# A change to a kernel

A Trainium2 kernel in raw Bass. Each change is traced through the code before it is run; then its result is given, and at the end why.

## The inputs

The reference program's inputs, by name, type and shape:

~~~text
x: float32 [4, 256, 64, 64]
L0_conv_W_in: float32 [32, 128]
L0_conv_W_x: float32 [64, 34]
L0_conv_W_dt: float32 [2, 64]
L0_conv_b_dt: float32 [64]
L0_conv_A_logs: float32 [64, 16]
L0_conv_Ds: float32 [64]
L0_conv_W_out: float32 [64, 32]
L0_conv_gn_w: float32 [256]
L0_conv_gn_b: float32 [256]
L1_conv_cv1_conv0_w: float32 [128, 256, 3, 3]
L1_conv_cv1_conv0_b: float32 [128]
L1_conv_cv1_offx_w: float32 [6, 256, 3, 3]
L1_conv_cv1_offx_b: float32 [6]
L1_conv_cv1_dscx_w: float32 [128, 256, 3]
L1_conv_cv1_dscx_b: float32 [128]
L1_conv_cv1_gnx_g: float32 [128]
L1_conv_cv1_gnx_b: float32 [128]
L1_conv_cv1_offy_w: float32 [6, 256, 3, 3]
L1_conv_cv1_offy_b: float32 [6]
L1_conv_cv1_dscy_w: float32 [128, 256, 3]
L1_conv_cv1_dscy_b: float32 [128]
L1_conv_cv1_gny_g: float32 [128]
L1_conv_cv1_gny_b: float32 [128]
L1_conv_cv1_fuse_w: float32 [128, 384]
L1_conv_cv1_fuse_b: float32 [128]
L1_conv_cv2_conv0_w: float32 [256, 128, 3, 3]
L1_conv_cv2_conv0_b: float32 [256]
L1_conv_cv2_offx_w: float32 [6, 128, 3, 3]
L1_conv_cv2_offx_b: float32 [6]
L1_conv_cv2_dscx_w: float32 [256, 128, 3]
L1_conv_cv2_dscx_b: float32 [256]
L1_conv_cv2_gnx_g: float32 [256]
L1_conv_cv2_gnx_b: float32 [256]
L1_conv_cv2_offy_w: float32 [6, 128, 3, 3]
L1_conv_cv2_offy_b: float32 [6]
L1_conv_cv2_dscy_w: float32 [256, 128, 3]
L1_conv_cv2_dscy_b: float32 [256]
L1_conv_cv2_gny_g: float32 [256]
L1_conv_cv2_gny_b: float32 [256]
L1_conv_cv2_fuse_w: float32 [256, 768]
L1_conv_cv2_fuse_b: float32 [256]
~~~

## The kernel

This version passes the check below. Parts that the changes do not touch are left out, as marked.

~~~python
import math
import concourse.bass as bass
from concourse import mybir
from contextlib import ExitStack
def two_layer_program(nc, w, out):
    F32 = mybir.dt.float32
    ALU = mybir.AluOpType
    ACT = mybir.ActivationFunctionType
    P = 128
    IMAGES, CH, H, W = 4, 256, 64, 64
    CC = CH // P
    QUADS, TOK = 4, 8
    TILE = 256
    TROWS = TILE // W
    TILES = H * W // TILE
    WIDE = 2 * TILE
    HALVES = 2
    GROUPS = 8
# ... lines 19 to 21 left out
    ARENA = 31744
# ... lines 23 to 28 left out
    with ctx:
        def sb(name, shape, dt=F32):
            return ctx.enter_context(nc.sbuf_tensor(name, shape, dt))
# ... lines 32 to 35 left out
        w_in_x = sb("w_in_x", [P, HALVES, P])
        w_in_z = sb("w_in_z", [P, HALVES, P])
        w_dts = sb("w_dts", [P, HALVES, 2 * QUADS])
        w_dt = sb("w_dt", [2 * QUADS, HALVES, P])
        w_bc = sb("w_bc", [P, HALVES, P])
        w_out = sb("w_out", [P, HALVES, P])
        w_flip = sb("w_flip", [P, HALVES, P])
        w_cb = sb("w_cb", [P, HALVES, P])
        half32 = sb("half32", [P, P])
        eye = sb("eye", [P, P])
        gather = sb("gather", [P, GPH, 32])
        w_spread = sb("w_spread", [P, GPH, P])
        copy_b = sb("copy_b", [P, P])
        copy_c = sb("copy_c", [P, P])
        a_neg = sb("a_neg", [P, GROUPS])
        ds = sb("ds", [P, HALVES])
        skip = sb("skip", [P, HALVES, P])
        bdt2 = sb("bdt2", [P, HALVES])
        gn0 = sb("gn0", [P, 2, CC])
        same64 = sb("same64", [P, P])
        img = sb("img", [P, CC, H + 2, W + 2])
        xt = sb("xt", [P, 2, CC, TILE])
        th = sb("th", [P, RB * W])
        wx = sb("wx", [P, 4224])
        c1_off = sb("c1_off", [P, CC, 3, 96])
        c2_off = sb("c2_off", [P, 3, 96])
        c2_dsc = sb("c2_dsc", [P, 6, 2 * P])
        pick = sb("pick", [P, 4, P])
        same4 = sb("same4", [P, P])
        v1 = sb("v1", [P, 8])
        v2 = sb("v2", [P, 16])
        off_b = sb("off_b", [4, 2])
        st1 = sb("st1", [P, 4, BLOCKS, 6])
        st0 = sb("st0", [P, CC, TILES, 6])
        gns = sb("gns", [P, 8, 4])
# ... lines 71 to 77 stand in the diff
            n = 1
            for d in shape:
                n *= d
            o = cursor[0] if at is None else at
            cursor[0] = o + n
            assert cursor[0] <= ARENA, cursor[0]
            names = "abcd"[:len(shape)]
# ... lines 85 to 89 left out
        per_tile = carve(2, 4, HALVES * WIDE)
        u, delta, du = [per_tile[:, :, n, :].rearrange("p k (h n) -> p k h n", h=HALVES) for n in range(3)]
        sp_e, yg = [per_tile[:, k, 3, :].rearrange("p (h n) -> p h n", h=HALVES) for k in range(2)]
        S = carve(2, BLKS, WIDE)
        bc = carve(WIDE)
        Y = carve(2, WIDE)
        z = carve(HALVES, WIDE)
        prod = yg[:, 1, :]
        g = carve(2, BLKS, WIDE)
        delta_s = carve(BY_DMA, WIDE)
        du_s = carve(BLKS, WIDE)
        brep = carve(BLKS, WIDE)
        crep = carve(2, BLKS, WIDE)
        gz = carve(2, HALVES, WIDE)
        sp_u = carve(HALVES, WIDE, at=ARENA - HALVES * WIDE)
        dt8 = sp_u[:, 0, :]
# ... lines 106 to 134 left out
        assert 4 * HALVES * WIDE <= PH * PW and cursor[0] <= PH * PW
# ... lines 136 to 146 left out
        p_misc = ps("p_misc", [P, 512])
# ... lines 148 to 150 left out
        a_exp = sem("a_exp")
        x_in = [sem("x_in0"), sem("x_in1")]
        misc_full = sem("misc_full")
        misc_free = sem("misc_free")
# ... lines 155 to 169 left out
        soft_vec = sem("soft_vec")
# ... lines 171 to 210 left out
        relu2_ok = sem("relu2_ok")
        f2_mm = sem("f2_mm")
        h2_ok = sem("h2_ok")
        res_ok = sem("res_ok")
        w1_in = sem("w1_in")
        w2_in = sem("w2_in")
        xv = w["x"].rearrange("b (c p) h w -> b p c (h w)", p=P)
# ... lines 218 to 231 stand in the diff
        D8 = 8
        KEPT = 16 * (BLKS + BY_DMA)
        PAIRS = TILES // 2
        XROWS = 2 * RB
        XPARTS = H // XROWS * CC
        class Tile:
            def __init__(self, base, k, buf, first=False, last=False):
                self.base, self.k, self.buf, self.first, self.last = base, k, buf, first, last
                self.misc = LEAD if first else LEAD - 1
                self.soft = 0
            def at(self, per_tile, more):
                return self.base * per_tile + (self.k * per_tile + more)
        def walk(eng, image, tile_steps):
            base = image * TILES
            for k in range(2):
                tile_steps(Tile(base, k, k, first=k == 0), k)
            with eng.Fori(1, PAIRS - 1) as tp:
                for k in range(2):
                    tile_steps(Tile(image * TILES + tp * 2, k, k), tp * 2 + k)
            for k in range(2):
                tile_steps(Tile(base, TILES - 2 + k, k, last=k == 1), TILES - 2 + k)
# ... lines 253 to 265 left out
        def rows(rb, shift):
            return slice(rb * RB + shift, rb * RB + shift + RB) if isinstance(rb, int) else bass.ds(rb * RB + shift, RB)
        def rows9(rb, shift):
            at = rb * RB + shift
            return slice(at, at + RB + 1) if isinstance(rb, int) else bass.ds(at, RB + 1)
        def rows10(rb):
            return slice(rb * RB, rb * RB + RB + 2) if isinstance(rb, int) else bass.ds(rb * RB, RB + 2)
        def stat(c, rb):
            return st1[:, c, rb, :] if isinstance(rb, int) else st1[:, c, bass.ds(rb, 1), :]
        def cols(rb):
            return slice(rb * PIX, rb * PIX + PIX) if isinstance(rb, int) else bass.ds(rb * PIX, PIX)
        def grid(a):
            return a.rearrange("p (h w) -> p h w", w=W)
        WEIGHTS = ((a_neg, "A_logs"), (w_in_x, "W_in_x"), (w_in_z, "W_in_z"), (w_dts, "W_dts"), (w_dt, "W_dt"),
                   (w_bc, "W_BC"), (w_out, "W_out"), (w_flip, "W_flip"), (ds, "Ds"), (bdt2, "b_dt"), (w_cb, "W_CB"), (half32, "half32"), (eye, "ident"), (gather, "gather"), (w_spread, "spread"),
# ... lines 281 to 286 left out
        def _(sp):
            for t, name in WEIGHTS:
                sp.dma_start(t[:], w[name]).then_inc(weights, 16)
            def load(image, t, k, images=xpair):
                at = t * TILE
                px = slice(at, at + TILE) if isinstance(t, int) else bass.ds(at, TILE)
# ... lines 293 to 297 left out
            def spread(n, dst, buf, gi, first, end, landed):
                rows = scr[n, buf, gi // GPH, D8 * (gi % GPH):D8 * (gi % GPH) + D8, first:end, :]
                sp.dma_start(dst.rearrange("p q c -> p (q c)"),
                             rows.rearrange("d q c -> d (q c)").unsqueeze(0).broadcast_to(
                                 (P // D8, D8, (end - first) * WIDE))).then_inc(landed, 16)
# ... lines 303 to 327 left out
            def tile_steps(T, t, image):
                nb = 1 - T.buf
                for gi in range(GROUPS):
                    if gi == 0 and not (isinstance(t, int) and t >= TILES - 2):
                        sp.wait_ge(misc_full, T.at(PER, (2 * PER if T.first else PER + 10) + LEAD))
                        load(image, t + 2, T.buf)
                    if gi < 6 or not T.last:
# ... lines 335 to 339 left out
                        if turn:
                            sp.wait_ge(delta_ok, T.at(1, 2))
                            keep_both(nb)
# ... lines 343 to 349 left out
            def one_image(image, nxt):
                first_spreads(Tile(image * TILES, 0, 0))
                walk(sp, image, lambda T, t: tile_steps(T, t, image))
                sp.dma_start(wx[:, 0:3840], w["block1"][:, 0:3840]).then_inc(w1_in, 16)
                sp.wait_ge(w_ready, image * (TILES * GROUPS * BLKS) + TILES * GROUPS * BLKS)
# ... lines 355 to 367 left out
                if nxt:
                    lead(Tile(image * TILES, TILES, 0))
                for k in range(2):
                    sp.wait_ge(stored[k], image * (8 * BLOCKS) + (8 * BLOCKS + 16))
                sp.sem_inc(img_free, 1)
# ... lines 373 to 379 left out
        def _(pool):
            for t in (img, th):
                nc.gpsimd.memset(t[:], 0.0).then_inc(cleared, 1)
            def weigh_c(T, buf, gi, more, q):
                if more == 0 and q == 3:
                    pool.wait_ge(misc_free, T.at(PER, (LEAD if T.first else LEAD - 1) + 1))
                if q:
                    pool.wait_ge(chain, T.at(CPER * GROUPS, CPER * more + BOTH[q]))
                else:
                    pool.wait_ge(outer, T.at(GROUPS, more + 1))
                nc.gpsimd.tensor_tensor(S[:, gi % 2, q, :], S[:, gi % 2, q, :], crep[:, buf, q, :],
                                        ALU.mult).then_inc(w_ready, 1)
            def products(T, gi, more, b_free):
                for q in range(BLKS):
                    if q % 2 == 0:
                        pool.wait_ge(du_in[q // 2], T.at(16 * GROUPS, 16 * more + 16))
                    if b_free is not None:
                        pool.wait_ge(misc_free, T.at(PER, b_free + q))
                    nc.gpsimd.tensor_tensor(g[:, gi % 2, q, :], du_s[:, q, :], brep[:, q, :],
                                            ALU.mult).then_inc(g_done, 1)
            def tile_steps(T, t):
                for gi in range(GROUPS):
                    if gi > 0:
                        weigh_c(T, T.buf, gi - 1, gi - 1, 0)
# ... lines 404 to 415 stand in the diff
            def mix_weights(image, rows, outer_sum, even, part):
                n = image * 6 + 3 * part
                tt = nc.gpsimd.tensor_tensor
                tt(outer_sum[:], rows[:, :, 0, :], rows[:, :, 2, :], add).then_inc(mixed_w, 1)
                pool.wait_ge(mixed_w, n + 1)
                tt(even[:], outer_sum[:], rows[:, :, 1, :], add).then_inc(mixed_w, 1)
                tt(rows[:, :, 1, :], outer_sum[:], rows[:, :, 1, :], sub).then_inc(mixed_w, 1)
                pool.wait_ge(mixed_w, n + 3)
            def mix_columns(src, dst, rb, done):
# ... lines 425 to 427 left out
                for j, (x, y, op) in enumerate(((a, c, sub), (b, c, add), (c, b, sub), (b, d, sub))):
# ... lines 429 to 452 left out
            with pool.Fori(0, IMAGES) as image:
                products(Tile(image * TILES, 0, 0), 0, 0, 10)
                walk(pool, image, tile_steps)
                weigh_c(Tile(image * TILES, TILES, 0), 1, GROUPS - 1, -1, 0)
                layer1(image)
        @block.tensor
        def _(pe):
            mm = nc.tensor.matmul
            QS = [slice(32 * q, 32 * q + 32) for q in range(QUADS)]
            def misc(T):
                pe.wait_ge(misc_free, T.at(PER, T.misc + 1))
                T.misc += 1
            def inner(T, buf, h):
                misc(T)
                mm(p_misc[:], w_in_x[:, h, :], xt[:, buf, :, :], start=True, stop=True).then_inc(misc_full, 1)
            def gates(T, buf, h):
                misc(T)
                i = mm(p_misc[:], w_in_z[:, h, :], xt[:, buf, :, :], start=True, stop=True)
                i.then_inc(misc_full, 1)
            def step_sizes(T, buf):
                misc(T)
                for h in range(HALVES):
                    i = mm(p_misc[0:8, :], w_dts[:, h, :], u[:, buf, h, :], start=h == 0, stop=h == 1)
                i.then_inc(misc_full, 1)
# ... lines 477 to 482 stand in the diff
                    i = mm(p_misc[:], w_bc[:, h, :], u[:, buf, h, :], start=h == 0, stop=h == 1)
                i.then_inc(misc_full, 1)
            def c_and_b(T, buf):
                misc(T)
                for h in range(HALVES):
                    i = mm(p_misc[:], w_cb[:, h, :], u[:, buf, h, :], start=h == 0, stop=h == 1)
                i.then_inc(misc_full, 1)
            def sum_states(T):
                misc(T)
                mm(p_misc[:], half32[:], prod, start=True, stop=True).then_inc(misc_full, 1)
            def repeat(T, wt, q):
                misc(T)
                mm(p_misc[:], wt[QS[q], :], bc[QS[q], :], start=True, stop=True).then_inc(misc_full, 1)
            def spread_delta(T, buf, gi, more, q, lead=False):
                if not lead:
                    pe.wait_ge(outer, T.at(GROUPS, more))
                mm(dec[:, q, :], w_spread[QS[q], gi % GPH, :], delta[QS[q], buf, gi // GPH, :],
                   start=True, stop=True).then_inc(delta_mm, 1)
            def outputs(T):
                pe.wait_ge(yg_ok, T.at(HALVES, 0))
                misc(T)
                for c, wt in enumerate((w_out, w_flip)):
                    for h in range(HALVES):
                        i = mm(p_misc[:, c * TILE:c * TILE + TILE], wt[:, h, :], yg[:, h, c * TILE:c * TILE + TILE],
                               start=h == 0, stop=h == 1)
                i.then_inc(misc_full, 1)
            def gather_y(T, buf, gi, more):
                pe.wait_ge(w_ready, T.at(BLKS * GROUPS, BLKS * more + BLKS))
                if gi % GPH == 0:
                    h = gi // GPH
                    mm(p_y[:], skip[:, h, :], u[:, buf, h, :], start=True, stop=False)
                    mm(p_y[:], eye[:], z[:, h, :], start=False, stop=False)
                for q in range(QUADS):
                    i = mm(p_y[QS[q], :], gather[:, gi % GPH, :], S[:, gi % 2, q, :],
                           start=False, stop=gi % GPH == GPH - 1)
                i.then_inc(y_done, 1)
            def misc_use(T, gi, slot):
                nb = 1 - T.buf
                if (gi, slot) == (1, 4) and not T.first:
                    outputs(T)
                if T.last:
                    return
                if (gi, slot) == (0, 2):
                    pe.wait_ge(x_in[nb], T.at(8, 16 if nb else 24))
                if (gi, slot) in ((0, 2), (0, 4)):
                    inner(T, nb, slot // 2 - 1)
                if (gi, slot) == (1, 2):
                    step_sizes(T, nb)
                if (gi, slot) in ((2, 1), (2, 3)):
                    step_sizes_out(T, slot // 2)
                if (gi, slot) == (3, 1):
# ... lines 534 to 540 stand in the diff
                if (gi, slot) in COPY_B:
                    repeat(T, copy_b, COPY_B.index((gi, slot)))
                if (gi, slot) in COPY_C:
                    repeat(T, copy_c, COPY_C.index((gi, slot)))
            def tile_steps(T, t):
                b, nb = T.buf, 1 - T.buf
                for gi in range(GROUPS):
                    misc_use(T, gi, 1)
                    if gi > 0 or not T.first:
# ... lines 550 to 553 left out
                    elif not T.first:
                        gather_y(T, nb, GROUPS - 1, -1)
                    for slot in (2, 3, 4):
                        misc_use(T, gi, slot)
            def begin(T, n):
                if n == 0:
                    pe.wait_ge(x_in[0], T.at(8, 16))
                    T.misc = 0
# ... lines 562 to 567 left out
            def lead(T, image):
                T.misc = 5
# ... lines 570 to 581 left out
            def norm_matmuls(image, use, cols, same):
                pe.wait_ge(gn_vec, image * NORM_VEC + (NORM_AT[use] + cols))
                mm(p_misc[:, 0:cols], same[:], mv[:, 0:cols, 0], start=True, stop=True).then_inc(gn_mm, 1)
                pe.wait_ge(gn_vec, image * NORM_VEC + (NORM_AT[use] + cols + 4))
                mm(p_misc[:, 0:cols], same[:], gns[:, 0, 0:cols], start=True, stop=True).then_inc(gn_mm, 1)
            def side_tap(n, rb, i):
                pe.wait_ge(pp_ev, n * 4 + (i + 1))
                for c in range(CC):
                    k = mm(p_dec[:, i % 2, :], c1_dsc[:, c, 3 * (i // 2) + 2 * (i % 2), :],
                           img[:, c, rows(rb, 1), 1:W + 1], start=c == 0, stop=c == CC - 1)
                k.then_inc(pp_mm, 1)
            def offsets(n2, rb, wt, src):
                pe.wait_ge(off_sum, n2 + 1)
                parts = [(c, dy) for c in range(len(wt)) for dy in range(3)]
                for c, dy in parts:
                    k = mm(p_du[0:96, 0, :], wt[c][:, dy, :], src[c][:, rows(rb, dy), 1:W + 1],
                           start=(c, dy) == parts[0], stop=(c, dy) == parts[-1])
                k.then_inc(off_mm, 1)
            def bend(n2, i):
# ... lines 601 to 603 left out
                mm(p_du[:, 1 + i % 2, :], pick[:, i, :], th[:], start=True, stop=True).then_inc(bc_mm, 1)
# ... lines 605 to 642 left out
            def fuse1(n, rb, k):
# ... lines 644 to 648 left out
                mm(p_du[:, k, :], c1_fuse[:, 2, :], m1[:, 1, cols(rb)], start=False, stop=True).then_inc(fuse_mm, 1)
# ... lines 650 to 681 left out
            def fuse2(n, rb, k, o):
# ... lines 683 to 687 left out
                for c in range(2):
                    mm(p_du[:, o, :], c2_fuse[:, c, os], at2[:, k, c, :], start=c == 0, stop=False)
                for c in range(4):
                    i = mm(p_du[:, o, :], c2_fuse[:, 2 + c, os], m2[:, c, cols(rb)], start=False, stop=c == 3)
                i.then_inc(f2_mm, 1)
            def layer1(image, nxt):
# ... lines 694 to 736 left out
                T = Tile(image * TILES, TILES, 0)
# ... lines 738 to 746 left out
            for s, n in ((pp_ev, 2), (off_sum, 1), (bc_used, 2), (cen_used, 2), (joined, 4), (halves, 2), (conv_ev, 2), (fuse_ev, 2), (o2_ev, 2),
                         (a2_ev, 2), (h2_ok, 2)):
                pe.sem_inc(s, n)
            pe.sem_inc(misc_free, 1)
            pe.sem_inc(misc_full, 2 * PER)
            pe.wait_ge(weights, NWEIGHTS)
            pe.wait_ge(cleared, 2)
            def one_image(image, nxt):
                lead(Tile(image * TILES, 0, 0), image)
# ... lines 756 to 763 stand in the diff
            for n in range(5):
                begin(T, n)
            with pe.Fori(0, IMAGES - 1) as image:
                one_image(image, True)
            one_image(IMAGES - 1, False)
        @block.scalar
        def _(act):
            fn = nc.scalar.activation
            def full(T):
                act.wait_ge(misc_full, T.at(PER, T.misc + 1 + 2 * PER))
                T.misc += 1
            def inner(T, buf, h):
                full(T)
                fn(u[:, buf, h, :], p_misc[:], ACT.Identity).then_inc(misc_free, 1)
            def gates(T, buf, h):
                full(T)
                i = fn(gz[:, buf, h, :], p_misc[:], ACT.Gelu)
                i.then_inc(misc_free, 1)
            def step_sizes(T):
                full(T)
# ... lines 784 to 790 stand in the diff
                    act.wait_ge(soft_act, T.at(SOFT, SOFT * more + n))
                if part == 0:
                    act.wait_ge(misc_free, T.at(PER, T.misc + 1))
                    fn(sp_e[:], sp_e[:], ACT.Exp, scale=-1.0).then_inc(soft_act, 1)
                    after(1)
                    fn(du[:, buf, :, :], sp_e[:], ACT.Relu, bias=logc[:, 0:1]).then_inc(soft_act, 1)
                if part == 1:
                    fn(sp_u[:], sp_e[:], ACT.Relu, scale=-1.0, bias=logc[:, 4:5]).then_inc(soft_act, 1)
                    after(3)
                    fn(sp_u[:], sp_u[:], ACT.Square, scale=-RISE, bias=logc[:, 5:6]).then_inc(soft_act, 1)
                    after(4)
                    fn(sp_u[:], sp_u[:], ACT.Identity, bias=logc[:, 6:7]).then_inc(soft_act, 1)
# ... lines 803 to 808 stand in the diff
            def repeat(T, dst, q):
                full(T)
                fn(dst[:, q, :], p_misc[:], ACT.Identity).then_inc(misc_free, 1)
            def outputs(T, t):
                full(T)
                rows = bass.ds(t * TROWS - (TROWS - 1), TROWS)
                fn(img[:, :, rows, 1:W + 1], p_misc[:].rearrange("p (c r w) -> p c r w", c=CC, w=W),
                   ACT.Identity).then_inc(misc_free, 1)
            def exps(T, gi, more, q, lead=False):
                if q == 0:
                    act.wait_ge(delta_mm, T.at(GROUPS, more + 1))
                else:
                    act.wait_ge(delta_in if q > 1 else delta1_in, T.at(16 * GROUPS, 16 * more + 16))
                    if not lead:
                        act.wait_ge(chain, T.at(CPER * GROUPS, CPER * (more - 1) + USED[q]))
                src = delta_s[:, q - 1, :] if q else dec[:, q, :]
                fn(dec[:, q, :], src, ACT.Exp, scale=a_neg[:, gi:gi + 1]).then_inc(exp_done if q else exp0_done, 1)
            def misc_use(T, t, gi, slot):
                nb = 1 - T.buf
                if (gi, slot) == (1, 4) and not T.first:
                    outputs(T, t)
                if T.last:
                    return
                if (gi, slot) == (0, 2) and not T.first:
                    act.wait_ge(y_done, T.at(GROUPS, 0))
                if (gi, slot) in ((0, 2), (0, 4)):
                    inner(T, nb, slot // 2 - 1)
                if (gi, slot) == (1, 2):
                    step_sizes(T)
                if (gi, slot) in ((2, 1), (2, 3)):
                    soft_in(T, nb, slot // 2)
                if (gi, slot) == (2, 4):
                    softplus(T, nb, 1, 0)
                if (gi, slot) == (3, 1):
                    b_and_c(T)
                    softplus(T, nb, 1, 1)
                if (gi, slot) == (4, 1) and not T.first:
# ... lines 846 to 852 stand in the diff
                    act.wait_ge(g_done, T.at(BLKS * GROUPS, BLKS * 7 + q + 1))
                    repeat(T, brep, q)
                if (gi, slot) in COPY_C:
                    if (gi, slot) == COPY_C[0] and not T.first:
                        act.wait_ge(w_ready, T.at(BLKS * GROUPS, 0))
                    repeat(T, crep[:, nb, :, :], COPY_C.index((gi, slot)))
                if (gi, slot) == (3, 4):
                    softplus(T, nb, 1, 2)
            def tile_steps(T, t):
                for gi in range(GROUPS):
# ... lines 863 to 870 left out
                    if gi or not T.first:
# ... lines 872 to 874 left out
            def begin(T, n):
                if n == 0:
                    T.misc = 0
# ... lines 878 to 883 left out
                if n == 4:
                    for part in range(3):
                        softplus(T, 0, 0, part)
            def lead(T, image):
                T.misc = 5
                b_and_c(T)
                T.misc += 2
# ... lines 891 to 899 left out
            def norm_root(image, use, cols):
                act.wait_ge(gn_vec, image * NORM_VEC + (NORM_AT[use] + cols + 5))
                fn(gns[:, 3, 0:cols], gns[:, 2, 0:cols], ACT.Sqrt, bias=eps[:]).then_inc(gn_act, 1)
            def tap_out(n, rb, i):
                act.wait_ge(pp_mm, n * 4 + (i + 1))
                fn(pp[:, i, rows(rb, 1), 1:W + 1], grid(p_dec[:, i % 2, :]), ACT.Identity).then_inc(pp_ev, 1)
            def tap_edges(n, rb):
                act.wait_ge(pp_ev, n * 4 + 6)
                for to, at in ((0, 1), (PW - 1, W)):
                    fn(pp[:, :, rows(rb, 1), to:to + 1], pp[:, :, rows(rb, 1), at:at + 1], ACT.Identity).then_inc(pads, 1)
            def tap_edge_rows(image, to, at, count):
                act.wait_ge(pads, image * PADS + count)
                fn(pp[:, :, to, :], pp[:, :, at, :], ACT.Identity).then_inc(pads, 1)
            def bends(n2, block):
                act.wait_ge(off_sum, n2 + 2)
                act.wait_ge(bc_mm, n2 * 4 + 4)
                fn(th[0:4, :], acc[0:4, :], ACT.Tanh, bias=off_b[:, block:block + 1]).then_inc(tanh_ok, 1)
# ... lines 917 to 924 left out
            def conv1(image, rb, k):
# ... lines 926 to 928 left out
                fn(at1[:, k, :], pre1[:, k, :], ACT.Silu, bias=v1[:, 0:1]).then_inc(conv_ev, 1)
            def second_half(tile, k, half):
                act.wait_ge(second, tile + 1)
                act.wait_ge(halves, tile * 2 + 2)
                fn(half[:, 2, :], four(k, 1), ACT.Identity).then_inc(second_out, 1)
            def relu1(rb):
                for m in range(2):
                    fn(m1[:, m, cols(rb)], m1[:, m, cols(rb)], ACT.Relu,
                       scale=gns[:, 4, m:m + 1], bias=gns[:, 5, m:m + 1]).then_inc(relu_ok, 1)
            def fuse1(n, rb, k):
                act.wait_ge(fuse_mm, n + 3)
                fn(hz[:, rows(rb, 1), 1:W + 1], grid(p_du[:, k, :]), ACT.Silu, bias=v1[:, 7:8]).then_inc(fuse_ev, 1)
            def block2_out(n, rb, m):
                for o in range(2):
                    act.wait_ge(o2_mm, n * 4 + (2 * m + o + 5))
                    fn(m2[:, 2 * m + o, cols(rb)], p_dec[:, o, :], ACT.Identity,
                       bias=v2[:, 2 + 2 * m + o:3 + 2 * m + o]).then_inc(o2_ev, 1)
# ... lines 946 to 952 left out
            def conv2(image, rb, k, m):
# ... lines 954 to 956 left out
                fn(at2[:, k, m, :], pre2[:, m, :], ACT.Silu, bias=v2[:, m:m + 1]).then_inc(a2_ev, 1)
            def relu2(rb):
                for c in range(4):
                    fn(m2[:, c, cols(rb)], m2[:, c, cols(rb)], ACT.Relu,
                       scale=gns[:, 4, c:c + 1], bias=gns[:, 5, c:c + 1]).then_inc(relu2_ok, 1)
            def fuse2(n, k, o, half):
# ... lines 963 to 965 left out
                fn(ht[:, k, o, :], p_du[:, o, :], ACT.Silu, bias=v2[:, 14 + o:15 + o]).then_inc(h2_ok, 1)
            def normed(image, use, cols):
                act.wait_ge(gn_vec, image * NORM_VEC + (NORM_AT[use] + cols + 9))
            def layer1(image, nxt):
# ... lines 970 to 1014 left out
                T = Tile(image * TILES, TILES, 0)
# ... lines 1016 to 1025 left out
            for s, n in ((bc_mm, 4), (fuse_mm, 2), (f2_mm, 4), (stored[0], 16), (stored[1], 16)):
                act.sem_inc(s, n)
            act.wait_ge(weights, NWEIGHTS)
            act.wait_ge(cleared, 2)
            fn(a_neg[:], a_neg[:], ACT.Exp).then_inc(a_exp, 1)
            act.wait_ge(a_exp, 2)
            act.wait_ge(consts, 3)
            fn(logc[:, 2:3], logc[:, 3:4], ACT.Ln, bias=logc[:, 1:2]).then_inc(a_exp, 1)
            def one_image(image, nxt):
# ... lines 1035 to 1042 stand in the diff
                    for c in range(CC):
                        part = img[:, c, 1 + r:1 + r + XROWS, 1:W + 1]
                        fn(part, part, ACT.Identity, scale=gns[:, 4, c:c + 1], bias=gns[:, 5, c:c + 1]).then_inc(x1_mul, 1)
                layer1(image, nxt)
            T = Tile(0, 0, 0)
            for n in range(5):
                begin(T, n)
# ... lines 1050 to 1053 left out
        def _(dve):
            tt = nc.vector.tensor_tensor
            stt = nc.vector.scalar_tensor_tensor
            class Chain:
                def __init__(self, T, gi):
                    self.T, self.gi, self.n = T, gi, 0
                def step(self, i):
                    i.then_inc(chain, 1)
                    self.n += 1
                    return self.n
                def after(self, n):
                    dve.wait_ge(chain, self.T.at(CPER * GROUPS, CPER * self.gi + n))
            def gate(T, buf, h, tile_more):
                dve.wait_ge(y_done, T.at(GROUPS, GPH * (h + 1) - GROUPS * (1 - tile_more) + 2))
                tt(yg[:, h, :], gz[:, buf, h, :], p_y[:], ALU.mult).then_inc(yg_ok, 1)
            def delta_step(T, buf, more, n):
                if n > 0:
                    dve.wait_ge(soft_vec, T.at(DSTEPS, DSTEPS * more + n))
# ... lines 1072 to 1078 stand in the diff
                if n == 2:
                    stt(out=delta[:, buf, :, :], in0=delta[:, buf, :, :], scalar=logc[:, 2:3], in1=sp_u[:],
                        op0=ALU.subtract, op1=ALU.add).then_inc(soft_vec, 1)
                if n == 3:
                    tt(du[:, buf, :, :], delta[:, buf, :, :], u[:, buf, :, :], ALU.mult).then_inc(delta_ok, 1)
            def tile_stats(T, t):
                dve.wait_ge(misc_free, T.at(PER, LEAD + (1 if T.last else 4)))
                for c in range(CC):
                    nc.vector.bn_stats(st0[:, c, bass.ds(t - 1, 1), :],
                                       img[:, c, bass.ds(t * TROWS - (TROWS - 1), TROWS), 1:W + 1]).then_inc(stats0, 1)
# ... lines 1089 to 1103 stand in the diff
                tt(S[:, at % 2, 0, :], dec[:, 0, :], Y[:, 0, :], ALU.mult).then_inc(outer, 1)
            def tile_steps(T, t):
                b, nb = T.buf, 1 - T.buf
                multiply, times_du = states_sum(T, 1)
                for gi in range(GROUPS):
                    k = Chain(T, gi)
                    s, a, x = [[v[:, n, :] for n in range(BLKS)] for v in (S[:, gi % 2, :, :], dec, g[:, gi % 2, :, :])]
                    f = [moved[:, n % 2, :] for n in range(7)]
                    y0, y1 = Y[:, 0, :], Y[:, 1, :]
                    soft, shared = gi == 4 and not T.last, gi == 5 and not T.last
                    dve.wait_ge(g_done, T.at(BLKS * GROUPS, BLKS * gi + BLKS))
                    dve.wait_ge(y_done, T.at(GROUPS, gi + 1))
                    dve.wait_ge(exp_done, T.at(3 * GROUPS, 3 * gi + 3))
                    if gi or not T.first:
                        k.after(-3)
                    m = k.step(tt(f[1], a[1], x[0], ALU.mult))
                    if gi or not T.first:
# ... lines 1121 to 1150 stand in the diff
                    assert m == USED[2]
                    if gi == 0 and not T.first:
                        gate(T, nb, 1, 0)
                    if gi == 4:
                        if not T.first:
                            dve.wait_ge(misc_free, T.at(PER, LEAD + (1 if T.last else 4)))
                        gate(T, b, 0, 1)
                    k.after(m)
                    m = k.step(tt(y1, f[5], x[2], ALU.add))
                    assert k.step(tt(s[2], s[2], f[5], ALU.add)) == BOTH[2]
                    k.after(m)
                    m = k.step(tt(f[6], a[1], y1, ALU.mult))
                    assert m == USED[1]
                    if shared:
                        dve.wait_ge(y_done, T.at(GROUPS, GPH + 3))
                        dve.wait_ge(delta_ok, T.at(1, 2))
                        times_du(nb)
                    k.after(m)
                    m = k.step(tt(y0, f[6], x[1], ALU.add))
                    assert k.step(tt(s[1], s[1], f[6], ALU.add)) == BOTH[1]
                    assert k.n == CPER
            def norm(image, use, cols, rows_stats, gain, shift, meanwhile=None):
# ... lines 1173 to 1185 left out
                counted(nc.vector.tensor_copy(r[1], p_misc[:, 0:cols]))
# ... lines 1187 to 1189 left out
                counted(tt(r[7], r[6], r[6], ALU.mult))
                ready()
                counted(tt(r[0], r[7], mv[:, 0:cols, 1], ALU.add))
                dve.wait_ge(gn_mm, image * (2 * NORMS) + (2 * use + 2))
                counted(nc.vector.tensor_copy(r[2], p_misc[:, 0:cols]))
# ... lines 1195 to 1197 left out
                counted(tt(r[4], r[3], gain, ALU.mult))
                ready()
                counted(tt(r[6], r[1], r[4], ALU.mult))
                ready()
                counted(tt(r[5], shift, r[6], ALU.subtract))
            class Count:
                def __init__(self, base, n):
                    self.base, self.n = base, n
                def step(self, i):
                    i.then_inc(vec1, 1)
                    self.n += 1
                def settled(self, but=0):
                    dve.wait_ge(vec1, self.base + (self.n - but))
            def offset_sum(v, n2):
# ... lines 1212 to 1214 left out
                v.step(nc.vector.tensor_copy(a4, off[1]))
# ... lines 1216 to 1218 left out
                tt(a4[:, :, 0:W - 1], off[2][:, :, 1:W], a4[:, :, 0:W - 1], ALU.add).then_inc(off_sum, 1)
            def weigh(v, n2, m, diffs, to, low):
# ... lines 1221 to 1226 left out
                for s in range(2):
                    stt(out=grid(low[s]), in0=grid(p_du[:, 1 + s, :]), scalar=0.0, in1=diffs[s][1],
                        op0=ALU.min, op1=ALU.mult).then_inc(bc_used, 1)
# ... lines 1230 to 1232 left out
            def block1_sample(v, image, rb, nxt):
# ... lines 1234 to 1236 left out
                for m in range(2):
# ... lines 1238 to 1263 left out
                    stt(out=m1[:, m, cols(rb)], in0=CENTRE[m], scalar=v1[:, 1 + m:2 + m], in1=to[0],
                        op0=ALU.add, op1=ALU.add).then_inc(cen_used, 1)
# ... lines 1266 to 1268 left out
            def join(tile, k, half, to):
# ... lines 1270 to 1273 left out
                for s, (j, op) in enumerate(((0, ALU.add), (3, ALU.subtract))):
                    dve.wait_ge(halves, tile * 2 + (s + 3))
                    stt(out=cols2[:, :, s], in0=half[:, s, :], scalar=0.5, in1=four(k, j),
                        op0=ALU.mult, op1=op).then_inc(joined, 1)
# ... lines 1278 to 1297 left out
            def block2_sample(v, image, rb, first, nxt):
# ... lines 1299 to 1302 left out
                for m in range(2):
# ... lines 1304 to 1317 left out
                    for s in range(2):
                        v.settled(1 - s)
                        tt(grid(to[s]), grid(to[s]), base[s], ALU.add).then_inc(s_ok, 1)
# ... lines 1321 to 1325 left out
            def residual(n20, r, k):
                for o in range(2):
                    dve.wait_ge(h2_ok, n20 + r * 4 + (2 * k + o + 3))
                    tt(grid(ht[:, k, o, :]), grid(ht[:, k, o, :]), img[:, o, rows(r * 2 + k, 1), 1:W + 1],
                       ALU.add).then_inc(res_ok, 1)
            def begin(image):
                T = Tile(image * TILES, 0, 0)
                for n in range(DSTEPS + 1):
                    delta_step(T, 0, 0, n)
            def layer1(image, nxt):
# ... lines 1336 to 1343 left out
                for part in (hz[:, 0, :], hz[:, PH - 1, :], hz[:, 1:H + 1, 0:1], hz[:, 1:H + 1, PW - 1:PW]):
                    nc.vector.memset(part, 0.0).then_inc(hz_clear, 1)
# ... lines 1346 to 1357 left out
                first = V1 * BLOCKS + 2
                block2_sample(Count(at, first), image, 0, True, True)
                with dve.Fori(1, BLOCKS - 1) as rb:
                    block2_sample(Count(at + rb * V2, first), image, rb, False, True)
                block2_sample(Count(at, first + V2 * (BLOCKS - 1)), image, BLOCKS - 1, False, False)
# ... lines 1363 to 1375 left out
            for s, n in ((tanh_ok, 1), (o2_mm, 4)):
                dve.sem_inc(s, n)
            dve.sem_inc(y_done, 2)
            dve.sem_inc(img_free, 1)
            dve.memset(eps[:], EPS).then_inc(consts, 1)
            dve.memset(gns[:], 0.0).then_inc(consts, 1)
            for n, value in enumerate((-SMALL, 1.0 + SMALL, 0.0, 0.0, SMALL, RISE * (SMALL + MID), REST)):
                dve.memset(logc[:, n:n + 1], value)
            dve.wait_ge(weights, NWEIGHTS)
            dve.wait_ge(cleared, 2)
            dve.wait_ge(a_exp, 1)
            nc.vector.tensor_scalar(a_neg[:], a_neg[:], -1.0, None, ALU.mult).then_inc(a_exp, 1)
            for h in range(HALVES):
                nc.vector.tensor_scalar(skip[:, h, :], ident[:], ds[:, h:h + 1], 2.0, ALU.mult, ALU.mult)
# ... lines 1390 to 1395 stand in the diff
                multiply()
                dve.wait_ge(delta_ok, lead.at(1, 1))
                times_du(0)
                walk(dve, image, tile_steps)
                T = Tile(image * TILES, TILES, 0)
                dve.wait_ge(chain, T.at(CPER * GROUPS, 0))
                last_step(T, 0, 0)
                gate(T, 1, 1, 0)
                dve.wait_ge(misc_free, T.at(PER, 1))
                for c in range(CC):
                    nc.vector.bn_stats(st0[:, c, TILES - 1, :],
                                       img[:, c, H - TROWS + 1:H + 1, 1:W + 1]).then_inc(stats0, 1)
                dve.wait_ge(stats0, image * (TILES * CC) + TILES * CC)
                norm(image, 0, CC, lambda c: st0[:, c, :, :], gn0[:, 0, :], gn0[:, 1, :])
                dve.wait_ge(x_again, image * 16 + 16)
                for r in range(0, H, XROWS):
                    for c in range(CC):
                        dve.wait_ge(x1_mul, image * XPARTS + (r // XROWS * CC + c + 1))
                        part = img[:, c, 1 + r:1 + r + XROWS, 1:W + 1]
                        tt(part, part, grid(x_old[:, c, r * W:(r + XROWS) * W]), ALU.add).then_inc(x1_ok, 1)
# ... lines 1416 to 1420 left out
def kernel(**inputs):
# ... lines 1422 to 1453 left out
    for name, at in (("copy_b", 0), ("copy_c", 16)):
# ... lines 1455 to 1460 left out
    d["ident"] = np.eye(128, dtype=np.float32)
# ... lines 1462 to 1499 left out
~~~

## The check

Each version is built for the chip and then run in the instruction-level simulator with its race detector on. The run must end, and the outputs must be finite and agree with the reference within bounds. A version can fail by a data race, a semaphore race, a deadlock, NaN or inf, wrong values, a read of memory that it has not written, or a refusal by the build. The simulator fills memory that was never written with NaN and refuses most reads of bytes that still belong to an earlier tile. The race detector takes semaphore waits and drains, with what follows from them, as order. Queue order serves between TensorE's matmuls and transposes, except in the row-tile case below; on another engine it does not order a compute instruction's write after an earlier compute instruction's read, whatever the distance. It also counts as data races, when nothing orders them, two engines on one PSUM bank and 32-partition quadrant, reads included; two matmuls from different row tiles of one tiling mode into one bank and quadrant; and two Pool instructions in which different Q7 cores both read or both write the same 16 partitions, the cores being counted from each operand's start partition. A wait on an engine's compute instruction covers its earlier compute instructions. Most reads of SBUF or PSUM bytes last written under another tensor's name are refused, padding included.

## Change 1, to the kernel above

~~~diff
--- before.py
+++ after.py
@@ -71,7 +71,7 @@
         mv = sb("mv", [P, 4, 2])
         eps = sb("eps", [P, 1])
         RISE, MID, REST = math.sqrt(0.3275552771), -0.7631784827, 0.8092182177
-        logc = sb("logc", [P, 7])
+        logc = sb("logc", [P, 8])
         arena = sb("arena", [P, ARENA])
         cursor = [0]
         def carve(*shape, at=None):
@@ -218,14 +218,15 @@
         xpair = w["x_pair"].rearrange("b (c p) h w -> b p c (h w)", p=P)
         scr = nc.dram_tensor("scr", (2, 2, HALVES, 32, QUADS, WIDE), F32, kind="Internal").ap()
         outv = out.rearrange("b (c p) h w -> b p c (h w)", p=P)
-        LEAD, PER = 18, 19
+        LEAD, PER = 18, 21
         DSTEPS, SOFT = 3, 6
         NORM_AT = [0, CC + 9, 2 * CC + 18]
         NORM_VEC = NORM_AT[2] + 4 + 9
         NORMS = 3
-        CPER = 15
-        USED = {3: 7, 2: 10, 1: 13}
-        BOTH = {3: 9, 2: 12, 1: 15}
+        CPER = 22
+        USED = {3: 13, 2: 17, 1: 20}
+        BOTH = {3: 16, 2: 19, 1: 22}
+        TOKENS = (slice(0, TILE), slice(TILE, WIDE))
         EXP_ORDER = (3, 2, 1, 0)
         COPY_B = ((6, 2), (6, 3), (6, 4), (7, 1))
         COPY_C = ((3, 4), (5, 4), (7, 2), (7, 4))
@@ -404,12 +405,12 @@
                     elif not T.first:
                         weigh_c(T, 1 - T.buf, GROUPS - 1, -1, 0)
                     if gi < 7 or not T.last:
-                        products(T, (gi + 1) % GROUPS, gi + 1, LEAD + 14 if gi == 7 else None)
+                        products(T, (gi + 1) % GROUPS, gi + 1, LEAD + 16 if gi == 7 else None)
                     for q in (3, 2, 1):
                         weigh_c(T, T.buf, gi, gi, q)
                     if gi == 4 and not T.last:
                         nb = 1 - T.buf
-                        pool.wait_ge(soft_vec, T.at(DSTEPS, 2 * DSTEPS))
+                        pool.wait_ge(misc_free, T.at(PER, LEAD + 12))
                         nc.gpsimd.tensor_tensor(du[:, nb, :, :], delta[:, nb, :, :], u[:, nb, :, :],
                                                 ALU.mult).then_inc(delta_ok, 1)
             add, sub = ALU.add, ALU.subtract
@@ -477,6 +478,13 @@
             def step_sizes_out(T, h):
                 misc(T)
                 mm(p_misc[:], w_dt[:, h, :], dt8[0:8, :], start=True, stop=True).then_inc(misc_full, 1)
+            def delta_sum(T, buf, h):
+                pe.wait_ge(soft_vec, T.at(DSTEPS, 2 * DSTEPS))
+                misc(T)
+                parts = delta[:, buf, h, :], du[:, buf, h, :], sp_u[:, h, :]
+                for n, part in enumerate(parts):
+                    i = mm(p_misc[:], eye[:], part, start=n == 0, stop=n == 2)
+                i.then_inc(misc_full, 1)
             def b_and_c(T, buf):
                 misc(T)
                 for h in range(HALVES):
@@ -534,7 +542,9 @@
                     b_and_c(T, nb)
                 if (gi, slot) in ((4, 1), (4, 2)):
                     gates(T, nb, slot - 1)
-                if (gi, slot) == (4, 4):
+                if (gi, slot) in ((4, 3), (4, 4)):
+                    delta_sum(T, nb, slot - 3)
+                if (gi, slot) == (5, 1):
                     c_and_b(T, nb)
                 if (gi, slot) == (5, 2):
                     sum_states(T)
@@ -756,8 +766,9 @@
                 walk(pe, image, tile_steps)
                 T = Tile(image * TILES, TILES, 0)
                 gather_y(T, 1, GROUPS - 1, -1)
-                T.misc = -1
+                T.misc = -3
                 outputs(T)
+                pe.sem_inc(misc_full, 2)
                 norm_matmuls(image, 0, CC, same64)
                 layer1(image, nxt)
             T = Tile(0, 0, 0)
@@ -784,7 +795,7 @@
                 fn(dt8[0:8, :], p_misc[0:8, :], ACT.Identity).then_inc(misc_free, 1)
             def soft_in(T, buf, h):
                 full(T)
-                fn(delta[:, buf, h, :], p_misc[:], ACT.Identity, bias=bdt2[:, h:h + 1])
+                fn(delta[:, buf, h, :], p_misc[:], ACT.Relu, bias=bdt2[:, h:h + 1])
                 fn(sp_e[:, h, :], p_misc[:], ACT.Abs, bias=bdt2[:, h:h + 1]).then_inc(misc_free, 1)
             def softplus(T, buf, more, part):
                 def after(n):
@@ -803,6 +814,10 @@
                 if part == 2:
                     after(2)
                     fn(du[:, buf, :, :], du[:, buf, :, :], ACT.Ln, bias=logc[:, 1:2]).then_inc(soft_act, 1)
+            def delta_sum(T, buf, h):
+                full(T)
+                act.wait_ge(a_exp, 4)
+                fn(delta[:, buf, h, :], p_misc[:], ACT.Identity, bias=logc[:, 7:8]).then_inc(misc_free, 1)
             def b_and_c(T):
                 full(T)
                 fn(bc[:], p_misc[:], ACT.Identity).then_inc(misc_free, 1)
@@ -846,7 +861,9 @@
                     act.wait_ge(yg_ok, T.at(HALVES, 0))
                 if (gi, slot) in ((4, 1), (4, 2)):
                     gates(T, nb, slot - 1)
-                if (gi, slot) in ((4, 4), (5, 2)):
+                if (gi, slot) in ((4, 3), (4, 4)):
+                    delta_sum(T, nb, slot - 3)
+                if (gi, slot) in ((5, 1), (5, 2)):
                     T.misc += 1
                 if (gi, slot) in COPY_B:
                     q = COPY_B.index((gi, slot))
@@ -1035,8 +1052,9 @@
                 lead(Tile(image * TILES, 0, 0), image)
                 walk(act, image, tile_steps)
                 T = Tile(image * TILES, TILES, 0)
-                T.misc = -1
+                T.misc = -3
                 outputs(T, TILES)
+                act.sem_inc(misc_free, 2)
                 norm_root(image, 0, CC)
                 act.wait_ge(gn_vec, image * NORM_VEC + (NORM_AT[0] + CC + 9))
                 for r in range(0, H, XROWS):
@@ -1072,7 +1090,7 @@
                 if n == 0:
                     dve.wait_ge(soft_act, T.at(SOFT, SOFT * more + SOFT))
                     stt(out=sp_u[:], in0=sp_e[:], scalar=SMALL, in1=sp_u[:],
-                        op0=ALU.min, op1=ALU.mult).then_inc(soft_vec, 1)
+                        op0=ALU.min, op1=ALU.mult).then_inc(soft_vec, DSTEPS if more else 1)
                 if n == 1:
                     stt(out=delta[:, buf, :, :], in0=delta[:, buf, :, :], scalar=0.0, in1=du[:, buf, :, :],
                         op0=ALU.max, op1=ALU.add).then_inc(soft_vec, 1)
@@ -1089,15 +1107,13 @@
             def states_sum(T, tile_more):
                 first = tile_more == 0
                 def multiply():
-                    dve.wait_ge(misc_full, T.at(PER, 2 * PER + (7 if first else LEAD + 10)))
+                    dve.wait_ge(misc_full, T.at(PER, 2 * PER + (7 if first else LEAD + 12)))
                     tt(prod, bc[:], p_misc[:], ALU.mult).then_inc(misc_free, 1)
                 def times_du(buf):
-                    dve.wait_ge(misc_full, T.at(PER, 2 * PER + (8 if first else LEAD + 11)))
+                    dve.wait_ge(misc_full, T.at(PER, 2 * PER + (8 if first else LEAD + 13)))
                     tt(z[:], p_misc[:].unsqueeze(1).broadcast_to((P, HALVES, WIDE)), du[:, buf, :, :],
                        ALU.mult).then_inc(misc_free, 1)
                 return multiply, times_du
-            def pair(a):
-                return a.rearrange("p (a b) -> p a b", a=2)
             def last_step(T, gi, more):
                 at = (gi - 1) % GROUPS
                 dve.wait_ge(exp0_done, T.at(GROUPS, more))
@@ -1121,30 +1137,28 @@
                         k.after(0)
                         last_step(T, gi, gi)
                     k.after(m)
-                    m = k.step(tt(s[1], f[1], x[1], ALU.add))
+                    for h in TOKENS:
+                        k.step(tt(s[1][:, h], f[1][:, h], x[1][:, h], ALU.add))
                     if shared:
                         multiply()
-                    k.after(m)
-                    m = k.step(tt(f[2], a[2], s[1], ALU.mult))
-                    if soft:
-                        delta_step(T, nb, 1, 0)
-                    k.after(m)
-                    m = k.step(tt(s[2], f[2], x[2], ALU.add))
-                    if soft:
-                        delta_step(T, nb, 1, 1)
-                    if gi == 2 and not T.first:
-                        tile_stats(T, t)
-                    k.after(m)
-                    m = k.step(tt(f[3], a[3], s[2], ALU.mult))
-                    if soft:
-                        delta_step(T, nb, 1, 2)
-                    k.after(m)
-                    m = k.step(tt(s[3], f[3], x[3], ALU.add))
-                    k.after(m)
-                    m = k.step(tt(pair(f[4]), pair(a[3]), pair(s[3])[:, ::-1, :], ALU.mult))
+                    for n in (2, 3):
+                        for h in TOKENS:
+                            k.after(k.n - 1)
+                            k.step(tt(f[n][:, h], a[n][:, h], s[n - 1][:, h], ALU.mult))
+                        if soft and n == 2:
+                            delta_step(T, nb, 1, 0)
+                        for h in TOKENS:
+                            k.after(k.n - 1)
+                            k.step(tt(s[n][:, h], f[n][:, h], x[n][:, h], ALU.add))
+                        if gi == 2 and n == 2 and not T.first:
+                            tile_stats(T, t)
+                    for h, mirror in (TOKENS[::-1], TOKENS):
+                        k.after(k.n - 1)
+                        m = k.step(tt(f[4][:, h], a[3][:, h], s[3][:, mirror], ALU.mult))
                     assert m == USED[3]
-                    k.after(m)
-                    m = k.step(tt(y0, f[4], x[3], ALU.add))
+                    for h in TOKENS[::-1]:
+                        k.after(k.n - 1)
+                        m = k.step(tt(y0[:, h], f[4][:, h], x[3][:, h], ALU.add))
                     assert k.step(tt(s[3], s[3], f[4], ALU.add)) == BOTH[3]
                     k.after(m)
                     m = k.step(tt(f[5], a[2], y0, ALU.mult))
@@ -1390,6 +1404,7 @@
             nc.vector.tensor_scalar(bdt2[:], bdt2[:], 2.0, None, ALU.mult).then_inc(consts, 1)
             dve.wait_ge(consts, 3)
             dve.wait_ge(a_exp, 3)
+            nc.vector.tensor_scalar(logc[:, 7:8], logc[:, 2:3], -1.0, None, ALU.mult).then_inc(a_exp, 1)
             def one_image(image, nxt):
                 lead = Tile(image * TILES, 0, 0)
                 multiply, times_du = states_sum(lead, 0)
~~~

### Trace

1. Hunks in order.
   - `logc` grows to 8 columns.
   - `PER` 19→21, `CPER` 15→22, new `USED`, `BOTH` and `TOKENS`.
   - Pool: `products` threshold `LEAD + 16`; the `du` product waits on `misc_free` instead of `soft_vec`.
   - PE: new `delta_sum` into `p_misc`, at (4,3) and (4,4); `c_and_b` moves to (5,1).
   - PE image end: `T.misc = -3`, `pe.sem_inc(misc_full, 2)`.
   - ACT: `soft_in` uses Relu; new `delta_sum` writes `delta`; two skips at (5,1) and (5,2); image end `-3` and `act.sem_inc(misc_free, 2)`.
   - DVE: `soft_vec` steps by 3 when `more`; `states_sum` thresholds +2; chain split into token halves; new write of `logc[:, 7:8]`.

2. `p_misc` uses per tile: inner 2, step_sizes 1, step_sizes_out 2, b_and_c 1, gates 2, delta_sum 2, c_and_b 1, sum_states 1, copies 8, outputs 1, total 21 = `PER`. The first tile starts at 18 and makes 20 uses, reaching 38. Tile 1 starts at 21+17 = 38. The last tile starts at 15·21+17 and makes one use, reaching 16·21−3. `T.misc = -3` matches, and outputs plus 2 give 16·21. The next image starts level.

3. Absolute positions in a tile: inner 19, 20; step_sizes and outputs by 21 (the first tile has no outputs but starts one higher); step_sizes_out 22, 23; b_and_c 24; C copy 25; gates 26, 27; delta_sum 28, 29; c_and_b 30; sum_states 31; C copy 32; first B copy 33. `misc_free` starts at 1.
   - `products` needs 34 = LEAD+16.
   - `multiply` needs full 30 = LEAD+12, and `times_du` 31 = LEAD+13.
   - Pool's `du` needs 30 = LEAD+12, meaning use 29 is done.
   - SP's `PER + 10 + LEAD` means use 28 of the previous tile, past the gates at 27 that last read `xt`.
   All agree.

4. Chain by hand: f1 = 1; s1 = 2, 3; f2 = 4, 5; s2 = 6, 7; f3 = 8, 9; s3 = 10, 11; f4 = 12, 13; y0 = 14, 15; s3+= 16; f5 = 17; y1 = 18; s2+= 19; f6 = 20; y0 = 21; s1+= 22. `USED` {13, 17, 20} and `BOTH` {16, 19, 22} hold, and so does `k.n == CPER`.

5. Is each half ordered behind its producer? `k.after(k.n - 1)` before f2's first half waits for 2 (s1 first half), and before the second for 3. For s2 the waits are 4 and 5. The first f4 trip has `h` = second half and `mirror` = first, waiting for 10, which wrote s3's first half; the second waits for 11. y0 takes the second half first, waiting for 12, which wrote it, then 13. The values equal those of the old reversed `pair` form.

6. Writes after reads on `moved`, two slots. f2 (slot 0) waits for 2, past the previous group's 21 and 22. f3 (slot 1) waits for at least 6, past f1's readers 2, 3. f4 waits for 10, past f2's readers 6, 7. f5 waits for 15, past 10, 11. f6 waits for 18, past 14 to 16. f1 of the next group waits at −3, which is 19, the last reader of f5. `s3+=` at 16 overwrites what 12, 13 read, and 13 has been waited for. ACT's `dec` writes use `USED`, where `a[3]` is last read at 13, `a[2]` at 17 and `a[1]` at 20. Closed.

7. `soft_vec`: `begin` gives 1+1+1 = 3 and fifteen tiles give 3 each, so 48 = 16·3 per image. PE waits for 6 relative, met by tile 0's single +3. The Trainium skill speaks of compute semaphores incremented by 1, and this instruction increments by 3. No printed builder line refuses it; a small risk remains.

8. Data of `delta_sum`. DVE's step 0 waits `soft_act` 12, whose last increment is the Ln into `du`, so the ACT writes of `delta` and `du` are covered. `sp_u` is DVE's own write, covered by `soft_vec`. ACT then rewrites `delta` half h after `misc_full`, behind PE's read of that half. Pool overwrites `du` after use 29, behind both PE reads. The next tile's `dt8`, `sp_e` and `sp_u` writes on ACT follow its wait on PE. Arithmetic: relu + ln term + `sp_u` − `logc[2]`, as before, since `logc[7]` is −`logc[2]`. `a_exp` reaches 4 through that DVE write, and ACT waits for 4. Closed.

9. Does ACT at (4,3) block the exps that DVE group 4 needs? PE (4,3) waits for DVE step 0 of group 4, which needs `exp_done` 15. The ACT loop lines are left out. The unchanged (6,2) entry waits `g_done` 29, hence Pool's products in group 6, behind `outer` 6, which DVE issues only after `exp_done` 21. So slot 2 of a group already comes after that group's q = 3, 2, 1 exps if the loop is uniform. PE's gather of group 3 needs Pool `weigh_c` after DVE `last_step(4)`, which precedes step 0. Pool's new wait sits at the end of its group 4. `multiply` in group 5 needs PE (5,1), which needs ACT (4,4), and ACT there depends at most on DVE group 4. No cycle appears.

10. Image end, ACT side. `misc_free` is base−2, outputs makes base−1, and the `sem_inc` makes base+1. DVE waits `T.at(PER, 1)` = base+1, which needs both increments, so their order does not matter.

11. Image end, PE side. With an offset of 2·PER, `misc_full` is base−3 before outputs; ACT's `full` waits base−2. `pe.sem_inc(misc_full, 2)` follows the matmuls with no wait. Could it satisfy ACT before the matmul's own +1? The Trainium skill (PSUM page) says that a sequencer increment can fire while a matmul is in flight, so on silicon base−1 could be reached early. The check's stated rule is that a wait on an engine's compute instruction covers its earlier compute instructions; if it held for this increment too, a wait met by it would still cover the matmuls. How `sem_inc` is built is not printed. This stays the most exposed point.

12. Weighing. Counts, thresholds, values and half-by-half orders all close. What remains is the bare PE increment of step 11, a semaphore race if it is treated as unordered with the matmul, and the increment of 3. Neither is certain from the printed lines, and the check's rule would favour the first if it held for a bare `sem_inc`. The riskiest new access is ACT's `delta` rewrite, closed by its wait on `misc_full`. The forecast is a pass, with moderate confidence.

Verdict before the run: it passes the check (chance of passing: 62 in 100).

### Result

The version failed with a semaphore race.

~~~text
SemaphoreRace: Activation (I-9309) waits for semaphore $106 misc_full >= 376, which can be met by PE (I-4527) (incremented it to 376) and also by PE (I-4528) (incremented it to 378): on hardware the wait may pass after either.
~~~

## Trying a fix

Step 11 found it: `Activation` (I-9309) waits for 376, I-4527 is the `outputs` matmul and I-4528 the bare +2, reaching 378. The +2 needs order after ACT's wait or after the matmul's increment; `norm_matmuls` supplies the first, waiting on `gn_vec` behind DVE's `misc_free` wait.

~~~diff
--- before.py
+++ after.py
@@ -769,6 +769,6 @@
                 T.misc = -3
                 outputs(T)
+                norm_matmuls(image, 0, CC, same64)
                 pe.sem_inc(misc_full, 2)
-                norm_matmuls(image, 0, CC, same64)
                 layer1(image, nxt)
             T = Tile(0, 0, 0)
~~~

ACT's wait precedes its `misc_free` increments. DVE waits for both before the statistics that lead to `gn_vec`, and PE waits on `gn_vec` before the moved +2, which is therefore ordered after ACT's wait. The total stays at a multiple of `PER`, and the next image's `misc_full` waits need that +2. ACT's bare +2 on `misc_free` is safe, since DVE's threshold counts both. A second fault hidden until now, perhaps in left-out lines, is the main risk. Chance of passing: 82 in 100.

The patched version passed the check.

The pass bears out the diagnosis in the check; the patched version was not run on a chip. The patch cures the fault: the pad comes behind waits that PE already made, so no wait is added and every part of the change stays. A `pe.wait_ge(misc_free, T.at(PER, 1))` before the pad would order it too (not run). The patched version also kept ACT's bare increment and the step of 3 on `soft_vec`. The printed lines show waits on `gn_vec` but not where it is raised, so the order that the patch takes from DVE's `misc_free` wait rests on left-out lines of `norm`.

## Why change 1 failed

An increment that a wait does not count, but that could help to meet it in place of one that it counts, is safe only when it is ordered after the wait or after the increments that the wait counted. PE's queue gave the pad neither order. Before the change, `T.misc = -1` and one increment on the matmul closed the image, with no pad behind it. On a chip ACT could read `p_misc` early, giving wrong data or a bank collision (not run).

The trace in hindsight. Step 11 reached the very place and even the right number, base−1, for an early `pe.sem_inc(misc_full, 2)`. It then excused it with the rule that a wait on an engine's compute instruction covers its earlier compute instructions, as if that held for a bare `sem_inc`, and step 12 forecast a pass on that. That rule does not settle whether the pad alone can meet the wait: base−3 plus 2 is already past the base−2 that step 11 gives for ACT. The skill warning cited there pointed the same way.

Step 3 gives inner as 19 and 20 for all tiles. That is true of the first; later tiles but the last, which has no inner, use 18 and 19, with step_sizes at 20 and outputs at 21. The later positions stand. Step 10's count holds: DVE's wait needs both ACT increments, and the patched version passed with them unchanged. The increment of 3 on `soft_vec`, doubted in step 7, also stays in the patched version; its pass settles nothing about that step for a chip.

To carry over. When a change pads a semaphore with a bare `sem_inc` after an engine instruction's `then_inc`, compute whether the pad alone, from the count before both, meets any pending wait. If it does, the wait no longer proves that the engine instruction has completed, unless the pad is ordered after that wait or after that instruction's increment.
